# A change to a kernel

A Trainium2 kernel in Tile for eight cores. Each change is traced through the code before it is run; then its result is given, and at the end why.

## The inputs

From the reference program:

~~~python
kernel_name = 'mk_recurrent_d1_jaxref_r8_5aaa19'
_drawn_inputs = setup_float32
def setup_float32(seed: int=0):
    np.random.seed(seed)
    _w = jnp.asarray
    def _L0_attn_setup():
        import jax, jax.numpy as jnp
        import numpy as np
        KEY_DIM = 128
        SCALE = KEY_DIM ** (-0.5)
        key = jax.random.key(0)
        k1, k2, k3, k4 = jax.random.split(key, 4)
        B, S, E = (4, 256, 128)
        x = jax.random.normal(k1, (B, S, E), dtype=jnp.float32)
        WQ = jax.random.normal(k2, (KEY_DIM, E), dtype=jnp.float32) * E ** (-0.5)
        WK = jax.random.normal(k3, (KEY_DIM, E), dtype=jnp.float32) * E ** (-0.5)
        WV = jax.random.normal(k4, (KEY_DIM, E), dtype=jnp.float32) * E ** (-0.5)
        return {'x': x, 'WQ': WQ, 'WK': WK, 'WV': WV}
    _L0_attn_in = _L0_attn_setup()
    def _L0_ffn_setup():
        import jax, jax.numpy as jnp
        import numpy as np
        EPS = 1e-06
        N_EXPERTS = 8
        def _rms_norm(x, scale, eps=EPS):
            mean_sq = jnp.mean(x.astype(jnp.float32) ** 2, axis=-1, keepdims=True)
            s = scale.astype(jnp.float32) * jax.lax.rsqrt(mean_sq + eps)
            return x * s.astype(x.dtype)
        def _dist2(x, y):
            nx = jnp.sum(x ** 2, axis=-1)[..., :, None]
            ny = jnp.sum(y ** 2, axis=-1)[..., None, :]
            return nx + ny - 2.0 * (x @ y.T)
        key = jax.random.key(0)
        ks = jax.random.split(key, 5)
        dim, hidden, E = (128, 256, N_EXPERTS)
        x = jax.random.normal(ks[0], (4, 256, dim), dtype=jnp.float32)
        scale = jnp.ones((dim,), dtype=jnp.float32)
        centroids = jax.random.normal(ks[1], (E, dim), dtype=jnp.float32)
        up_w = jax.random.normal(ks[2], (E, dim, hidden * 2), dtype=jnp.float32) * dim ** (-0.5)
        down_w = jax.random.normal(ks[3], (E, hidden, dim), dtype=jnp.float32) * hidden ** (-0.5)
        return {'x': x, 'scale': scale, 'centroids': centroids, 'up_w': up_w, 'down_w': down_w}
    _L0_ffn_in = _L0_ffn_setup()
    _d = {'L0_attn_x': _L0_attn_in['x'], 'L0_attn_WQ': _L0_attn_in['WQ'], 'L0_attn_WK': _L0_attn_in['WK'], 'L0_attn_WV': _L0_attn_in['WV'], 'L0_ffn_scale': _L0_ffn_in['scale'], 'L0_ffn_centroids': _L0_ffn_in['centroids'], 'L0_ffn_up_w': _L0_ffn_in['up_w'], 'L0_ffn_down_w': _L0_ffn_in['down_w']}
    _x0 = _d['L0_attn_x']
    _d['L0_attn_x'] = jax.random.normal(jax.random.fold_in(jax.random.key(0), 1), (4, 512, 128), dtype=_x0.dtype)
    del _x0
    return _d
def setup_float32(seed=0):
    import zlib
    import numpy as np
    out = dict(_drawn_inputs(seed))
    spreads = {'L0_ffn_scale': (1.0, 0.2)}
    factors = {}
    for name, (base, spread) in spreads.items():
        noise = np.random.default_rng([zlib.crc32(name.encode()), seed]).standard_normal(out[name].shape)
        drawn = base * np.exp(spread * noise) if base else spread * noise
        out[name] = jnp.asarray(drawn.astype(out[name].dtype))
    for name, factor in factors.items():
        out[name] = (out[name] * factor).astype(out[name].dtype)
    return out
def setup_inputs():
    return {k: jnp.asarray(v).astype(jnp.bfloat16) for k, v in setup_float32(0).items()}
~~~

## The kernel

This version passes the check below.

~~~python
from contextlib import ExitStack
import concourse.bass as bass
import concourse.tile as tile
from concourse import mybir
from concourse.libnrt import PhysicalAddress
from concourse.replica_groups import get_dma_mask_from_physical
BF = mybir.dt.bfloat16
F32 = mybir.dt.float32
ALU = mybir.AluOpType
ACT = mybir.ActivationFunctionType
AX = mybir.AxisListType
NEG = -1.0e30
SCALE = 128.0 ** -0.5
def input_shard_spec():
    return {"L0_attn_x": (("core_a", "core_b"), None, None)}
def kernel(tc, ins, outs):
    nc = tc.nc
    x, out = ins["L0_attn_x"], outs[0]
    wq, wk, wv = ins["L0_attn_WQ"], ins["L0_attn_WK"], ins["L0_attn_WV"]
    scale, cent = ins["L0_ffn_scale"], ins["L0_ffn_centroids"]
    up, down = ins["L0_ffn_up_w"], ins["L0_ffn_down_w"]
    mm = nc.tensor.matmul
    dve, act, gp, pe = nc.vector, nc.scalar, nc.gpsimd, nc.tensor
    with ExitStack() as es:
        pool = es.enter_context(tc.sbuf_pool(name="sb", bufs=1))
        ps = es.enter_context(tc.psum_pool(name="ps", bufs=1))
        def sb(shape, dt, name):
            return pool.tile(shape, dt, name=name)
        def bank(tag, name, dt=F32):
            return ps.tile([128, 512 if dt == F32 else 1024], dt, name=name, tag=tag)
        def fl(ap):
            return ap.rearrange("p a b -> p (a b)")
        every = [sb([128, 8, 128], BF, f"every{i}") for i in range(2)]
        res = [sb([128, 128], BF, f"res{i}") for i in range(2)]
        with tc.manual_schedule():
            x_sb = sb([128, 4, 128], BF, "x_sb")
            cent_sb = sb([128, 128], BF, "cent_sb")
            sc_d = sb([128, 1], BF, "sc_d")
            wqk = sb([128, 2, 128], BF, "wqk")
            wv_sb = sb([128, 128], BF, "wv_sb")
            up_sb = sb([128, 8, 512], BF, "up_sb")
            dn_sb = sb([128, 8, 2, 128], BF, "dn_sb")
            one = sb([128, 128], BF, "one")
            dve.memset(one[:], 1.0)
            dve.memset(cent_sb[:], 0.0)
            nc.sync.dma_start(out=x_sb[:].rearrange("p (h q) e -> p h (q e)", q=2), in_=x.rearrange("b (h p q) e -> p (b h) (q e)", p=128, q=2))
            act.preload_act_table_set("natural_log_exp_and_others")
            act.dma_start(out=sc_d[:], in_=scale.rearrange("(d o) -> d o", o=1))
            nc.sync.dma_start(out=cent_sb[0:8, :], in_=cent[:, :])
            act.dma_start(out=wqk[:, 0, :], in_=wq[:, :])
            nc.sync.dma_start(out=wqk[:, 1, :], in_=wk[:, :])
            nc.sync.dma_start(out=wv_sb[:], in_=wv[:, :])
            nc.sync.dma_start(out=up_sb[:, 0:4], in_=up[0:4].rearrange("e d h -> d e h"))
            nc.sync.dma_start(out=up_sb[:, 4:8], in_=up[4:8].rearrange("e d h -> d e h"))
            nc.sync.dma_start(out=dn_sb[:], in_=down.rearrange("e (p k) d -> p e k d", k=2))
            zero = sb([128, 128], BF, "zero")
            dve.memset(zero[:], 0.0)
            mone = sb([128, 128], BF, "mone")
            dve.memset(mone[:], -1.0)
            hneg = sb([128, 128], BF, "hneg")
            dve.memset(hneg[:], -0.5)
            eps = sb([128, 1], F32, "eps")
            dve.memset(eps[:], 1e-11)
            mhalf = sb([128, 2], F32, "mhalf")
            dve.memset(mhalf[:], -0.5)
            vpar = dve.partition_id() % 2
            ident = sb([128, 128], BF, "ident")
            gp.affine_select(out=ident[:], in_=one[:], pattern=[[1, 128]], compare_op=ALU.is_equal, fill=0.0, base=0, channel_multiplier=-1)
            mS = sb([128, 3, 128], BF, "mS")
            for k, op in ((0, ALU.is_gt), (1, ALU.is_ge)):
                gp.affine_select(out=mS[:, k], in_=zero[:], pattern=[[-1, 128]], compare_op=op, fill=NEG, base=0, channel_multiplier=1)
            ident2 = sb([128, 128], BF, "ident2")
            gp.tensor_scalar(ident2[:], ident[:], 2.0, None, ALU.mult)
            scf = sb([128, 1], F32, "scf")
            gp.tensor_copy(scf[:], sc_d[:])
            own = lambda i: bass.ds(vpar + 2 * i, 1)
            xv = x_sb[:].rearrange("p (i q) d -> p i q d", q=2)
            fill_t = bank("P5", "fill")
            def warm(n, w=512):
                for _ in range(n):
                    mm(fill_t[:, 0:w].rearrange("p (a b) -> p a b", b=32), lhsT=one[:], rhs=one[:, 0:32].rearrange("p (a b) -> p a b", a=1).broadcast_to([128, w // 32, 32]), start=True, stop=True)
            warm(4)
            S = [bank(f"S{i}", f"S{i}") for i in range(2)]
            def prefill(i, q):
                c = 256 * i + 128 * q
                mm(S[i][:, c:c + 128], lhsT=ident[:], rhs=mS[:, 1 + q, :], start=(q == 0), stop=False, skip_group_check=True)
            dve.tensor_copy(mS[:, 2], mS[:, bass.ds(vpar, 1), :])
            for i in range(2):
                prefill(i, 0)
                prefill(i, 1)
            xl = sb([128, 4, 128], BF, "xl")
            st = sb([128, 4, 6], F32, "st")
            mv = sb([128, 4, 2], F32, "mv")
            chl = sb([128, 2, 8], BF, "chl")
            c2 = sb([128, 8], F32, "c2")
            sq = sb([128, 8], F32, "sq")
            shl = sb([128, 2, 8], BF, "shl")
            xoT = sb([128, 2, 128], BF, "xoT")
            lnv = sb([128, 2], F32, "lnv")
            rr = sb([128, 2], F32, "rr")
            nbx = sb([128, 2], F32, "nbx")
            ve = sb([128, 4], F32, "ve")
            rs = sb([128, 4], F32, "rs")
            nb = sb([128, 4], F32, "nb")
            w2 = sb([128, 2, 2, 8], F32, "w2")
            uw = sb([128, 2, 8], F32, "uw")
            lg = sb([128, 2, 8], F32, "lg")
            lmax = sb([128, 2, 1], F32, "lmax")
            oh = sb([128, 2, 8], BF, "oh")
            xr = sb([128, 2, 128], BF, "xr")
            xn = sb([128, 4, 128], BF, "xn")
            xrT = sb([128, 2, 128], BF, "xrT")
            xnT = sb([128, 4, 128], BF, "xnT")
            wvT = sb([128, 128], BF, "wvT")
            A = sb([128, 128], BF, "A")
            M = sb([128, 2, 4, 128], BF, "M")
            xre = sb([128, 2, 8, 128], BF, "xre")
            zT = sb([128, 256], BF, "zT")
            nm = sb([128, 2], F32, "nm")
            tiles = {"S0": S[0], "S1": S[1]}
            def pt(name, dt=F32):
                if name not in tiles:
                    tiles[name] = bank(tags[name], name, dt)
                return tiles[name]
            tg = sb([128, 2, 2, 128], F32, "tg")
            ug = sb([128, 2, 2, 128], F32, "ug")
            ac = sb([128, 2, 2, 128], BF, "ac")
            ae = sb([128, 2, 2, 8, 128], BF, "ae")
            gf = sb([128, 2, 128], BF, "gf")
            o_sb = sb([128, 2, 128], BF, "o_sb")
            rsum = sb([128, 2], F32, "rsum")
            rinv = sb([128, 2], F32, "rinv")
            pr = sb([128, 2, 4, 128], BF, "pr")
            pT = sb([128, 2, 4, 128], BF, "pT")
            uT = sb([128, 2, 128], BF, "uT")
            engines = {"A": act, "D": dve, "G": gp, "P": pe}
            def copy(eng, dst, src, scale=None):
                if eng is act:
                    act.activation(dst, src, ACT.Copy, scale=1.0 if scale is None else scale)
                elif scale is None:
                    eng.tensor_copy(dst, src)
                else:
                    eng.tensor_scalar(dst, src, scale, None, ALU.mult)
            def bn(e, j):
                dve.bn_stats(out=st[:, j], in_=x_sb[:, own(j), :] if j < 2 else xl[:, j])
            def agg(e, j):
                dve.bn_aggr(out=mv[:, j], in_=st[:, j])
            def take(e, h):
                dve.tensor_copy(xl[:, 2 * h:2 * h + 2].rearrange("p i (q d) -> p i q d", q=1), xv[:, :, bass.ds(vpar * -1 + 1 if h else vpar, 1), :])
            def var_eps(e, h):
                gp.tensor_scalar(ve[:, 2 * h:2 * h + 2], mv[:, 2 * h:2 * h + 2, 1], 1e-5, None, ALU.add)
            def var_pow(e, h):
                gp.tensor_tensor(rs[:, 2 * h:2 * h + 2], ve[:, 2 * h:2 * h + 2], mhalf[:], ALU.pow)
            def rms_ln(e):
                act.activation(lnv[:], mv[:, 0:2, 1], ACT.Ln, bias=eps[:], scale=1.0 + 1e-6)
            def rms_exp(e):
                act.activation(mv[:, 0:2, 1], lnv[:], ACT.Exp, scale=0.5)
            def rms_inv(e):
                if e is act:
                    act.activation(rr[:], lnv[:], ACT.Exp, scale=-0.5)
                else:
                    dve.reciprocal(rr[:], mv[:, 0:2, 1])
            def exp_table(e):
                act.preload_act_table_set("exp_and_others")
            def rms_bias(e):
                dve.scalar_tensor_tensor(nbx[:], mv[:, 0:2, 0], -1.0, rr[:], ALU.mult, ALU.mult)
            def norm_bias(e, h):
                dve.scalar_tensor_tensor(nb[:, 2 * h:2 * h + 2], mv[:, 2 * h:2 * h + 2, 0], -1.0, rs[:, 2 * h:2 * h + 2], ALU.mult, ALU.mult)
            def standardize(e, dst, j, r, b):
                if e is act:
                    act.activation(dst, xl[:, j], ACT.Identity, bias=b, scale=r)
                else:
                    e.tensor_scalar(dst, xl[:, j], mv[:, j, 0:1], r, ALU.subtract, ALU.mult)
            def rms(e, i):
                standardize(e, xr[:, i], i, rr[:, i:i + 1], nbx[:, i:i + 1])
            def norm(e, j):
                standardize(e, xn[:, j], j, rs[:, j:j + 1], nb[:, j:j + 1])
            first = set()
            def mm_part(tile, c, lhsT, rhs):
                mm(pt(tile)[:, c:c + 8], lhsT=lhsT, rhs=rhs, start=tile not in first, stop=True, skip_group_check=True)
                first.add(tile)
            def cent_t(e, k):
                pe.transpose(pt("p_c2" if k else "p_c", BF)[:, 0:8], cent_sb[:], ident[:, 0:8])
            def cent_hi(e):
                dve.tensor_tensor(chl[:, 0], pt("p_c")[:, 0:8], sc_d[:].broadcast_to([128, 8]), ALU.mult)
            def cent_full(e):
                dve.tensor_tensor(c2[:], pt("p_c")[:, 0:8], sc_d[:].broadcast_to([128, 8]), ALU.mult)
            def cent_lo(e):
                dve.tensor_tensor(chl[:, 1], c2[:], chl[:, 0], ALU.subtract)
            def sq_hi(e):
                act.activation(shl[:, 0], pt("p_c2")[:, 0:8], ACT.Square)
            def sq_full(e):
                act.activation(sq[:], pt("p_c2")[:, 0:8], ACT.Square)
            def sq_lo(e):
                e.tensor_tensor(shl[:, 1], sq[:], shl[:, 0], ALU.subtract)
            def sum_mm(e, k):
                mm_part("p_n", 0, mone[:], chl[:, k])
            def norm_mm(e, k):
                mm_part("p_n", 8, hneg[:], shl[:, k])
            def x_t(e, i):
                pe.transpose(pt("p_x", BF)[:, 128 * i:128 * i + 128], xl[:, i], ident[:])
            def x_tc(e):
                copy(e, fl(xoT[:]), pt("p_x")[:, 0:256])
            def logit_mm(e, k):
                for i in range(2):
                    mm_part("p_l", 8 * i, xoT[:, i], chl[:, k])
            def offsets(e):
                dve.tensor_tensor(w2[:], pt("p_n")[:, 0:16].rearrange("p (o s e) -> p o s e", o=1, s=2).broadcast_to([128, 2, 2, 8]), mv[:, 0:2].rearrange("p i (s o) -> p i s o", o=1).broadcast_to([128, 2, 2, 8]), ALU.mult)
            def offset(e):
                dve.tensor_tensor(uw[:], w2[:, :, 0], w2[:, :, 1], ALU.add)
            def logits(e):
                dve.tensor_tensor(lg[:], pt("p_l")[:, 0:16].rearrange("p (i e) -> p i e", i=2), uw[:], ALU.add)
            def gate_max(e):
                dve.tensor_reduce(lmax[:, :, 0], lg[:], AX.X, ALU.max)
            def one_hot(e):
                dve.tensor_tensor(oh[:], lg[:], lmax[:].broadcast_to([128, 2, 8]), ALU.is_ge)
            def norm_t(e, j):
                pe.transpose(pt("p_xo" if j < 2 else "p_xt", BF)[:, 128 * (j % 2):128 * (j % 2) + 128], xn[:, j], ident[:])
            def norm_tc(e, h):
                copy(e, xnT[:, h:4:2], pt("p_xt" if h else "p_xo")[:, 0:256].rearrange("p (j t) -> p j t", j=2))
            def rms_t(e, i):
                pe.transpose(pt("p_r", BF)[:, 128 * i:128 * i + 128], xr[:, i], ident[:])
            def rms_tc(e, i):
                copy(e, xrT[:, i], pt("p_r")[:, 128 * i:128 * i + 128], scf[:])
            def mask(e, i, e0):
                for x_ in range(e0, e0 + 4):
                    pe.transpose(pt(f"pm{i}", BF)[:, 128 * x_:128 * x_ + 128], oh[:, i, x_:x_ + 1].broadcast_to([128, 128]), ident[:])
            def mask_ps(i, e0, n):
                return pt(f"pm{i}")[:, 128 * e0:128 * (e0 + n)].rearrange("p (e t) -> p e t", e=n)
            def mask_c(e, i):
                copy(e, fl(M[:, i]), pt(f"pm{i}")[:, 512:1024])
            def masked_in(e, i, e0, n):
                dve.tensor_tensor(xre[:, i, e0:e0 + n], xrT[:, i:i + 1].broadcast_to([128, n, 128]), mask_ps(i, e0, n), ALU.mult)
            def up_proj(e, i, k, e0, n):
                h = pt(f"h{i}{k}")
                for x_ in range(e0, e0 + n):
                    for v in (1, 0):
                        mm(h[:, 128 * v:128 * v + 128], lhsT=up_sb[:, x_, 256 * v + k:256 * v + 256:2], rhs=xre[:, i, x_], start=(x_ == 0 and v == 1), stop=(x_ == 7), skip_group_check=True)
            def tanh_g(e, i, k):
                act.activation(tg[:, i, k], pt(f"h{i}{k}")[:, 128:256], ACT.Tanh, scale=0.5)
            def gate(e, i, k):
                dve.scalar_tensor_tensor(ug[:, i, k], tg[:, i, k], 1.0, pt(f"h{i}{k}")[:, 128:256], ALU.add, ALU.mult)
            def gated(e, i, k):
                dve.tensor_tensor(ac[:, i, k], ug[:, i, k], pt(f"h{i}{k}")[:, 0:128], ALU.mult)
            def masked_act(e, i, k, e0, n):
                e.tensor_tensor(ae[:, i, k, e0:e0 + n], ac[:, i, k:k + 1].broadcast_to([128, n, 128]), M[:, i, e0 - 4:e0 - 4 + n] if e0 >= 4 else mask_ps(i, e0, n), ALU.mult)
            def skip_add(e, i):
                mm(pt(f"py{i}")[:, 0:128], lhsT=ident2[:], rhs=xn[:, i], start=True, stop=False, skip_group_check=True)
            left = [16, 16]
            def down_proj(e, i, k, e0, n):
                for x_ in range(e0, e0 + n):
                    left[i] -= 1
                    mm(pt(f"py{i}")[:, 0:128], lhsT=ae[:, i, k, x_], rhs=dn_sb[:, x_, k], start=False, stop=(left[i] == 0), skip_group_check=True)
            def fill(e, w):
                warm(1, w)
            def qk(e):
                mm(pt("p_a")[:, 0:128], lhsT=wqk[:, 0], rhs=wqk[:, 1], start=True, stop=True)
            def qk_c(e):
                copy(e, A[:], pt("p_a")[:, 0:128])
            nk = (256, 512)
            def query(e):
                mm(pt("p_z")[:, 0:256].rearrange("p (i t) -> p i t", i=2), lhsT=A[:], rhs=xnT[:, 0:4:2], start=True, stop=True)
            def query_c(e):
                copy(e, zT[:], pt("p_z")[:, 0:256], SCALE)
            def scores(e, i):
                mm(S[i][:, 0:nk[i]], lhsT=zT[:, 128 * i:128 * i + 128], rhs=fl(xnT[:])[:, 0:nk[i]], start=False, stop=True, skip_group_check=True)
            def row_max(e, i):
                dve.tensor_reduce(nm[:, i:i + 1], S[i][:, 0:nk[i]], AX.X, ALU.max, negate=True)
            def softmax_exp(e, i):
                act.activation(fl(pr[:, i])[:, 0:nk[i]], S[i][:, 0:nk[i]], ACT.Exp, bias=nm[:, i:i + 1], accum_out=rsum[:, i:i + 1])
            def recip(e, i):
                dve.reciprocal(rinv[:, i:i + 1], rsum[:, i:i + 1])
            def prob_t(e, i):
                for j in range(2 * i + 2):
                    pe.transpose(pt(f"pp{i}", BF)[:, 128 * j:128 * j + 128], pr[:, i, j], ident[:])
            def prob_tc(e, i):
                copy(e, fl(pT[:, i])[:, 0:nk[i]], pt(f"pp{i}")[:, 0:nk[i]])
            def mix(e, i):
                for j in range(2 * i + 2):
                    mm(pt(f"pu{i}")[:, 0:128], lhsT=xn[:, (0, 2, 1, 3)[j]], rhs=pT[:, i, j], start=(j == 0), stop=(j == 2 * i + 1))
            def mix_c(e, i):
                copy(e, uT[:, i], pt(f"pu{i}")[:, 0:128])
            def value_t(e):
                pe.transpose(pt("p_wv", BF)[:, 0:128], wv_sb[:], ident[:])
            def value_tc(e):
                copy(e, wvT[:], pt("p_wv")[:, 0:128])
            def attend(e, i):
                mm(pt(f"po{i}")[:, 0:128], lhsT=uT[:, i], rhs=wvT[:], start=True, stop=True)
            def attend_c(e, i):
                copy(e, o_sb[:, i], pt(f"po{i}")[:, 0:128], rinv[:, i:i + 1])
            def silu(e, i):
                act.activation(gf[:, i], pt(f"py{i}")[:, 0:128], ACT.Silu, scale=0.5)
            def gate_out(e, i):
                dve.tensor_tensor(gf[:, i], gf[:, i], o_sb[:, i], ALU.mult)
            def add_x(e, i):
                dve.tensor_tensor(res[i][:], gf[:, i], xl[:, i], ALU.add)
            tags = dict(item.split(":") for item in """
                p_c2:P0 p_c:P1 p_x:P2 p_n:P3 p_a:P1 p_l:P0 p_wv:P3 p_r:P1 pm0:P5 p_xo:P0 pm1:P2 h00:P3 h01:P1 p_xt:P0 p_z:P4
                h10:P0 py0:P4 pp0:S0 h11:P1 pp1:P3 py1:S0 pu0:P0 pu1:P3 po0:P0 po1:P3
            """.split())
            order = """
                bn(1)D fill(224)P cent_t(1)P bn(0)D cent_t(0)P take(0)D sq_hi()A agg(1)D agg(0)D cent_hi()D sq_full()A
                cent_full()D take(1)D sq_lo()D cent_lo()D bn(2)D fill(224)P x_t(1)P var_eps(0)G rms_ln()A rms_exp()A x_t(0)P
                bn(3)D x_tc()A norm_mm(0)P var_pow(0)G sum_mm(0)P fill(256)P norm_mm(1)P sum_mm(1)P rms_inv()A rms(0)G qk()P
                qk_c()A offsets()D agg(2)D fill(288)P logit_mm(0)P offset()D rms(1)D exp_table()A logit_mm(1)P logits()D
                agg(3)D gate_max()D value_t()P value_tc()A var_eps(1)G var_pow(1)G one_hot()D fill(288)P rms_t(1)P fill(384)P
                rms_t(0)P norm(0)D norm(1)D rms_tc(0)D rms_tc(1)A mask(0,0)P mask(0,4)P masked_in(0,0,2)D norm(2)G norm_t(1)P
                norm_t(0)P mask(1,4)P mask(1,0)P up_proj(0,0,0,2)P masked_in(0,2,2)D up_proj(0,1,0,2)P norm(3)D norm_tc(0)A
                masked_in(0,4,4)D mask_c(0)D norm_t(3)P mask_c(1)A query()P up_proj(0,1,2,2)P masked_in(1,0,4)D
                masked_in(1,4,4)D query_c()A norm_t(2)P norm_tc(1)A up_proj(0,0,2,2)P up_proj(0,1,4,4)P scores(0)P
                tanh_g(0,1)A row_max(0)D up_proj(0,0,4,4)P tanh_g(0,0)A gate(0,1)D gated(0,1)D gate(0,0)D up_proj(1,0,0,4)P
                scores(1)P row_max(1)D skip_add(0)P softmax_exp(0)A masked_act(0,1,6,2)G recip(0)D up_proj(1,0,4,4)P
                prob_t(0)P up_proj(1,1,0,4)P up_proj(1,1,4,4)P tanh_g(1,0)A softmax_exp(1)A gated(0,0)D prob_tc(0)A
                masked_act(0,1,4,2)G gate(1,0)D masked_act(0,0,6,2)D gated(1,0)D prob_t(1)P masked_act(0,1,0,4)D
                masked_act(0,0,4,2)G down_proj(0,0,6,2)P skip_add(1)P tanh_g(1,1)A prob_tc(1)A recip(1)D masked_act(0,0,0,4)D
                mix(0)P down_proj(0,1,6,2)P down_proj(0,0,4,2)P gate(1,1)D masked_act(1,0,4,2)G down_proj(0,1,4,2)P mix_c(0)D
                gated(1,1)D silu_table()A masked_act(1,1,0,4)D masked_act(1,1,4,2)D down_proj(1,0,4,2)P mix(1)P attend(0)P
                down_proj(0,1,0,4)P masked_act(1,0,6,2)G down_proj(1,0,6,2)P down_proj(0,0,0,4)P down_proj(1,1,4,2)P
                masked_act(1,1,6,2)G mix_c(1)A down_proj(1,1,6,2)P down_proj(1,1,0,4)P silu(0)A attend_c(0)D attend(1)P
                attend_c(1)A masked_act(1,0,0,4)D gate_out(0)D down_proj(1,0,0,4)P silu(1)A add_x(0)D gate_out(1)D add_x(1)D
            """
            def silu_table(e):
                act.preload_act_table(ACT.Silu)
            steps = {f.__name__: f for f in (bn, agg, take, var_eps, var_pow, rms_ln, rms_exp, rms_inv, exp_table, rms_bias, norm_bias, standardize, rms, norm, cent_t, cent_hi, cent_full, cent_lo, sq_hi, sq_full, sq_lo, sum_mm, norm_mm, x_t, x_tc, logit_mm, offsets, offset, logits, gate_max, one_hot, norm_t, norm_tc, rms_t, rms_tc, mask, mask_c, masked_in, up_proj, tanh_g, gate, gated, masked_act, skip_add, down_proj, fill, qk, qk_c, query, query_c, scores, row_max, softmax_exp, recip, prob_t, prob_tc, mix, mix_c, value_t, value_tc, attend, attend_c, silu, gate_out, add_x, silu_table)}
            for item in order.split():
                name, rest = item.split("(")
                args, eng = rest.split(")")
                steps[name](engines[eng], *[int(a) for a in args.split(",") if a])
        ov = out.rearrange("b (i p q) e -> i p b (q e)", p=128, i=2)
        with tc.collective(replica_groups=[list(range(8))], shared_outs=[t[:] for t in every], sems=2) as cc:
            for arm in tc.SwitchCoreId([mybir.EngineType.Pool, mybir.EngineType.SP], n=128):
                lgc = arm.logical
                base = lgc - lgc % 8
                r = lgc % 8
                k = int(arm)
                chip = range(k - k % 8, k - k % 8 + 8)
                dst = [q for q in chip if PhysicalAddress.from_phys(q).to_logical() == base][0]
                pa = PhysicalAddress.from_phys(dst)
                mask = get_dma_mask_from_physical(k, dst)
                n = sum(bin(get_dma_mask_from_physical(q, dst)).count("1") for q in chip)
                for i in range(2):
                    cc.remote_dma(every[i][:, r, :], res[i][:], remote_sem=cc.sems[i], pid=pa.pnc, routing_id=pa.rid, dma_engine_mask=mask)
                if r == 0:
                    for i in range(2):
                        cc.wait_inc(cc.sems[i], n, acquire=[every[i][:]])
                        nc.sync.dma_start(out=ov[i], in_=every[i][:].rearrange("p (b q) e -> p b (q e)", b=4))
~~~

## The check

Each version is built for the chip and then run in the instruction-level simulator with its race detector on. The run must end, and the outputs must be finite and agree with the reference within bounds. A version can fail by a data race, a semaphore race, a deadlock, NaN or inf, wrong values, a read of memory that it has not written, or a refusal by the build. The simulator fills memory that was never written with NaN and refuses most reads of bytes that still belong to an earlier tile. Tile gives a tile its slot at its first write; tiles of one tag take their slots in the order in which the code first writes them, while other ready work may be reordered; a deadlock over slots is found when the kernel is built.

## Change 1, to the kernel above

~~~diff
--- before.py
+++ after.py
@@ -295,29 +295,30 @@
             def add_x(e, i):
                 dve.tensor_tensor(res[i][:], gf[:, i], xl[:, i], ALU.add)
             tags = dict(item.split(":") for item in """
-                p_c2:P0 p_c:P1 p_x:P2 p_n:P3 p_a:P1 p_l:P0 p_wv:P3 p_r:P1 pm0:P5 p_xo:P0 pm1:P2 h00:P3 h01:P1 p_xt:P0 p_z:P4
-                h10:P0 py0:P4 pp0:S0 h11:P1 pp1:P3 py1:S0 pu0:P0 pu1:P3 po0:P0 po1:P3
+                p_c:P0 p_c2:P1 p_x:P2 p_n:P3 p_a:P0 p_l:P1 p_r:P3 p_wv:P1 pm0:P2 p_xo:P5 pm1:P4 h01:P3 h00:P5 p_z:P0 p_xt:P1
+                h11:P1 py0:P5 h10:P0 pp0:S0 pp1:P3 py1:S1 pu0:S0 po0:S0 pu1:P0 po1:P0
             """.split())
             order = """
-                bn(1)D fill(224)P cent_t(1)P bn(0)D cent_t(0)P take(0)D sq_hi()A agg(1)D agg(0)D cent_hi()D sq_full()A
-                cent_full()D take(1)D sq_lo()D cent_lo()D bn(2)D fill(224)P x_t(1)P var_eps(0)G rms_ln()A rms_exp()A x_t(0)P
-                bn(3)D x_tc()A norm_mm(0)P var_pow(0)G sum_mm(0)P fill(256)P norm_mm(1)P sum_mm(1)P rms_inv()A rms(0)G qk()P
-                qk_c()A offsets()D agg(2)D fill(288)P logit_mm(0)P offset()D rms(1)D exp_table()A logit_mm(1)P logits()D
-                agg(3)D gate_max()D value_t()P value_tc()A var_eps(1)G var_pow(1)G one_hot()D fill(288)P rms_t(1)P fill(384)P
-                rms_t(0)P norm(0)D norm(1)D rms_tc(0)D rms_tc(1)A mask(0,0)P mask(0,4)P masked_in(0,0,2)D norm(2)G norm_t(1)P
-                norm_t(0)P mask(1,4)P mask(1,0)P up_proj(0,0,0,2)P masked_in(0,2,2)D up_proj(0,1,0,2)P norm(3)D norm_tc(0)A
-                masked_in(0,4,4)D mask_c(0)D norm_t(3)P mask_c(1)A query()P up_proj(0,1,2,2)P masked_in(1,0,4)D
-                masked_in(1,4,4)D query_c()A norm_t(2)P norm_tc(1)A up_proj(0,0,2,2)P up_proj(0,1,4,4)P scores(0)P
-                tanh_g(0,1)A row_max(0)D up_proj(0,0,4,4)P tanh_g(0,0)A gate(0,1)D gated(0,1)D gate(0,0)D up_proj(1,0,0,4)P
-                scores(1)P row_max(1)D skip_add(0)P softmax_exp(0)A masked_act(0,1,6,2)G recip(0)D up_proj(1,0,4,4)P
-                prob_t(0)P up_proj(1,1,0,4)P up_proj(1,1,4,4)P tanh_g(1,0)A softmax_exp(1)A gated(0,0)D prob_tc(0)A
-                masked_act(0,1,4,2)G gate(1,0)D masked_act(0,0,6,2)D gated(1,0)D prob_t(1)P masked_act(0,1,0,4)D
-                masked_act(0,0,4,2)G down_proj(0,0,6,2)P skip_add(1)P tanh_g(1,1)A prob_tc(1)A recip(1)D masked_act(0,0,0,4)D
-                mix(0)P down_proj(0,1,6,2)P down_proj(0,0,4,2)P gate(1,1)D masked_act(1,0,4,2)G down_proj(0,1,4,2)P mix_c(0)D
-                gated(1,1)D silu_table()A masked_act(1,1,0,4)D masked_act(1,1,4,2)D down_proj(1,0,4,2)P mix(1)P attend(0)P
-                down_proj(0,1,0,4)P masked_act(1,0,6,2)G down_proj(1,0,6,2)P down_proj(0,0,0,4)P down_proj(1,1,4,2)P
-                masked_act(1,1,6,2)G mix_c(1)A down_proj(1,1,6,2)P down_proj(1,1,0,4)P silu(0)A attend_c(0)D attend(1)P
-                attend_c(1)A masked_act(1,0,0,4)D gate_out(0)D down_proj(1,0,0,4)P silu(1)A add_x(0)D gate_out(1)D add_x(1)D
+                fill(224)P cent_t(0)P bn(1)D bn(0)D take(0)D agg(1)D agg(0)D cent_t(1)P sq_full()A fill(224)P x_t(1)P
+                var_eps(0)G var_pow(0)G cent_full()D sq_hi()A fill(128)P norm_mm(0)P cent_hi()D rms_ln()A x_t(0)P take(1)D
+                sq_lo()D cent_lo()D sum_mm(0)P rms_exp()A bn(3)D fill(96)P norm_mm(1)P rms_inv()D sum_mm(1)P offsets()D qk()P
+                rms_bias()D x_tc()A fill(288)P logit_mm(0)P logit_mm(1)P rms(0)A fill(512)P fill(128)P rms_t(0)P offset()D
+                bn(2)D logits()D rms(1)G norm_bias(0)D gate_max()D value_t()P rms_t(1)P agg(3)D agg(2)D var_eps(1)G
+                var_pow(1)G norm(1)A rms_tc(0)A one_hot()D mask(0,0)P mask(0,4)P norm(0)D norm_t(0)P norm_t(1)P mask(1,0)P
+                rms_tc(1)A masked_in(0,0,2)D value_tc()D masked_in(0,2,2)D mask(1,4)P norm(2)D norm_tc(0)A up_proj(0,1,0,2)P
+                masked_in(0,4,4)D up_proj(0,0,0,2)P up_proj(0,0,2,2)P masked_in(1,0,4)D qk_c()A query()P query_c()D
+                exp_table()A norm_t(2)P up_proj(0,1,2,2)P norm(3)G norm_t(3)P up_proj(0,0,4,4)P up_proj(0,1,4,4)P tanh_g(0,0)A
+                norm_tc(1)D mask_c(0)A masked_in(1,4,4)D gate(0,0)D tanh_g(0,1)A scores(0)P up_proj(1,1,0,4)P row_max(0)D
+                gated(0,0)D masked_act(0,0,6,2)G gate(0,1)D scores(1)P mask_c(1)A softmax_exp(0)A up_proj(1,1,4,4)P
+                tanh_g(1,1)A row_max(1)D skip_add(0)P recip(0)D gated(0,1)D up_proj(1,0,0,4)P prob_t(0)P softmax_exp(1)A
+                up_proj(1,0,4,4)P prob_t(1)P prob_tc(0)A skip_add(1)P gate(1,1)D masked_act(0,1,4,2)D gated(1,1)D
+                masked_act(0,0,4,2)G mix(0)P masked_act(0,1,0,4)D masked_act(1,1,6,2)D down_proj(0,1,4,2)P down_proj(0,0,4,2)P
+                masked_act(0,0,0,4)D masked_act(0,1,6,2)G tanh_g(1,0)A down_proj(0,1,0,4)P gate(1,0)D masked_act(1,1,4,2)G
+                down_proj(0,0,6,2)P down_proj(0,0,0,4)P mix_c(0)D prob_tc(1)A down_proj(0,1,6,2)P silu_table()A attend(0)P
+                gated(1,0)D mix(1)P mix_c(1)A down_proj(1,1,6,2)P masked_act(1,1,0,4)D down_proj(1,1,0,4)P
+                masked_act(1,0,0,4)D down_proj(1,0,0,4)P down_proj(1,1,4,2)P attend_c(0)D attend(1)P silu(0)A
+                masked_act(1,0,6,2)D masked_act(1,0,4,2)G recip(1)D attend_c(1)A gate_out(0)D add_x(0)D down_proj(1,0,4,2)P
+                down_proj(1,0,6,2)P silu(1)A norm_bias(1)D gate_out(1)D add_x(1)D
             """
             def silu_table(e):
                 act.preload_act_table(ACT.Silu)
~~~

### Trace

1. The diff, hunk by hunk.
   - `tags`: every PSUM tile except `h01` (P3), `p_x` (P2), `p_n` (P3), `pp0` (S0) and `pp1` (P3) gets a new tag. The lists become P0: p_c, p_a, p_z, h10, pu1, po1. P1: p_c2, p_l, p_wv, p_xt, h11. P2: p_x, pm0. P3: p_n, p_r, h01, pp1. P4: pm1. P5: fill_t, p_xo, h00, py0. S0: S0, pp0, pu0, po0. S1: S1, py1.
   - `order`: every step moves. Engines change for some: `sq_lo()` stays D, `rms_inv()D`, `rms(0)A`, `rms(1)G`, `norm(1)A`, `norm(2)D`, `norm(3)G`, `value_tc()D`, `query_c()D`, `norm_tc(1)D`, `rms_tc(0)A`, `rms_tc(1)A`, several `masked_act`. `rms_bias()D`, `norm_bias(0)D` and `norm_bias(1)D` are called now. The fills get new widths. No semaphore, shape or SBUF tile changes.

2. Space. Eight tags of one 2 KiB bank each make 16 KiB per partition, all of PSUM, as before. The `BF` tiles are 1024 × 2 bytes, also one bank. This closes.

3. Tag P0: does any tile start before its predecessor's last access in code order? `cent_t(0)P` writes p_c; readers are `cent_full()D` and `cent_hi()D`. `qk()P` writes p_a after both; `qk_c()A` is the only reader. `query()P` follows `qk_c()A` directly; `query_c()D` reads p_z. `up_proj(1,0,0,4)P` opens h10 later; its readers are `tanh_g(1,0)A`, `gate(1,0)D`, `gated(1,0)D`. `mix(1)P` stands right after `gated(1,0)D`, and `attend(1)P` after `mix_c(1)A`. No overlap.

4. Tag P1: p_c2 is read by `sq_full()A` and `sq_hi()A`, both before `logit_mm(0)P`. p_l ends at `logits()D`; `value_t()P` is after it. p_wv ends at `value_tc()D`; `norm_t(2)P` is after it. p_xt ends at `norm_tc(1)D`; `up_proj(1,1,0,4)P` is after it. No overlap.

5. Tags P2, P3, P4. p_x ends at `x_tc()A`, before `mask(0,0)P`. p_n ends at `offsets()D`, before `rms_t(0)P`. p_r ends at `rms_tc(1)A`, before `up_proj(0,1,0,2)P`. h01 ends at `gated(0,1)D`, before `prob_t(1)P` opens pp1. pm1 is alone in P4, so its late read in `masked_act(1,0,0,4)D` meets no successor; pm0's late read `masked_act(0,0,0,4)D` likewise has none in P2.

6. Tag P5: is there a fill after p_xo takes the slot of `fill_t`? The last fills are `fill(512)P fill(128)P` before `rms_t(0)P`; `norm_t(0)P` comes much later, and no fill stands after it. p_xo ends at `norm_tc(0)A`, before `up_proj(0,0,0,2)P`. h00 ends at `gated(0,0)D`, before `skip_add(0)P`. Closed.

7. Tags S0 and S1. S0 is prefilled, then `scores(0)P`, `row_max(0)D`, `softmax_exp(0)A`; `prob_t(0)P` is after these. `prob_tc(0)A` precedes `mix(0)P`; `mix_c(0)D` precedes `attend(0)P`. S1 ends at `softmax_exp(1)A`, before `skip_add(1)P`. So every slot wait points backward in the code. All engines keep code order and every data producer found below also stands earlier, so no cycle can form.

8. Does the centroid chain still feed its readers? `sq_full` and `sq_hi` write `sq` and `shl[:,0]` before `sq_lo()D`. `cent_full` and `cent_hi` precede `cent_lo()D`. p_n: `norm_mm(0)P` is first, with `start=tile not in first`, so it clears the bank's bits and writes columns 8 to 15. `sum_mm(0)P` then finds clear bits in columns 0 to 7 and overwrites; the second calls accumulate. The Trainium skill's PSUM page gives this as the working idiom for groups in one bank with disjoint columns. p_l behaves alike for columns 0 and 8.

9. `rms_exp` overwrites the variance in `mv[:, 0:2, 1]`. Does `var_eps(0)G` still get the raw variance? It stands before `rms_exp()A`, so the tracked write-after-read edge keeps it. `rms_ln()A` also precedes. `rms_inv()D` takes the branch `dve.reciprocal(rr[:], mv[:, 0:2, 1])`, which needs the overwritten value; it stands after `rms_exp()A`. `offsets()D` wants mean and rms, and also stands after it.

10. `rms(0)A` is a new path: `bias=b, scale=r` with `nbx` and `rr`. `rms_bias()D` writes `nbx = -mean*rr` before it. The result x·rr − mean·rr equals (x − mean)·rr of the other branch. `norm(1)A` uses `nb[:,1:2]` and `rs`; `norm_bias(0)D` and `var_pow(0)G` stand before it. Both operands are F32 [128,1] in SBUF, which ACTIVATE takes. Identity runs under the ln/exp set; the skill lists identity among the cheap fillers of every set. `norm_bias(1)D` writes `nb[:,2:4]`, read by nobody, from ready operands.

11. Statistics: `bn(3)D` and `bn(2)D` read `xl[:,3]` and `xl[:,2]` after `take(1)D`. `agg(3)D agg(2)D` precede `var_eps(1)G`, and `norm(2)D`, `norm(3)G` follow `var_pow(1)G`. `rms(1)G` needs `rr`, ready. All GpSimd steps touch SBUF only: `masked_act` on G is called with e0 of 4 or 6, so it takes `M` and not PSUM.

12. Experts. `masked_in(0,0,2)`, `(0,2,2)`, `(0,4,4)` precede the up projections of the same experts; `masked_in(1,0,4)` and `(1,4,4)` precede those of i=1, where `up_proj(1,1,4,4)P` comes well after. Each h tile starts with expert 0, v=1. `mask_c(0)A` precedes the first `masked_act(0,0,6,2)G`; `mask_c(1)A` precedes `masked_act(1,1,6,2)D`.

13. Down projections, i=0: (1,4,2), (0,4,2), (1,0,4), (0,6,2), (0,0,4), (1,6,2) sum to 16 with each expert and half once. `left[0]` reaches 0 at the last. i=1: (1,6,2), (1,0,4), (0,0,4), (1,4,2), (0,4,2), (0,6,2) also 16. Each `ae` piece is written earlier: for example `masked_act(0,1,6,2)G` before `down_proj(0,1,6,2)P`, and `masked_act(1,0,4,2)G` before `down_proj(1,0,4,2)P`. `silu(0)` and `silu(1)` follow their last parts.

14. Attention: `query()P` needs `A` (`qk_c()A`) and `xnT[:,0:4:2]` (`norm_tc(0)A`), both before. `scores(0)P` needs `xnT[1]`, from `norm_tc(1)D` before. `attend(0)P` has `wvT` from `value_tc()D`. `attend_c(1)A` needs `rinv[:,1]`; `recip(1)D` stands just before. `gate_out(1)D` follows both `silu(1)A` and `attend_c(1)A`.

15. Table sets: Tanh and Exp run after `exp_table()A`, with `tanh_g(1,0)A` the last of them before `silu_table()A`; only Copy and Silu follow. Ln and both Exp of `rms` precede `exp_table`. Each set contains what runs under it.

16. Bank sharing in time: pm0 is read by `mask_c(0)A` and by DVE, h tiles by ACT and DVE. Tile serializes same-bank pairs of engines, so no unordered pair arises. DVE steps have one PSUM input each: `gated` reads `ug` from SBUF, `masked_act` reads `ac` from SBUF.

17. No fault was found. The riskiest new access is `norm_t(0)P` taking P5 from the warm-up tile, closed by the last `fill(128)P` before `rms_t(0)P`; next is `rms(0)A` reading `nbx`, closed by `rms_bias()D`. The forecast is a pass, with a small doubt left for the Identity activation with pointer scale and bias.

Verdict before the run: it passes the check (chance of passing: 92 in 100).

### Result

The version passed the check.

## Why change 1 passed

A near version read memory that it had not written, or went out of bounds:

~~~text
concourse.bass_interp.WorkerFailure: Worker process crashed during simulation: 1 (exit code 1), 2 (exit code 1), 3 (exit code 1), 4 (exit code 1), 5 (exit code 1), 6 (exit code 1), 7 (exit code 1), 8 (exit code 1)
Worker 1 raised RuntimeError: Attempt to read data for sbuf tensor o_sb_197 (id: 59) accessed memory that's uninitialized
(The other workers' errors are in this exception's `raised`, and on stderr.)
~~~

From that version to this one:

~~~diff
--- before.py
+++ after.py
@@ -296,27 +296,28 @@
                 dve.tensor_tensor(res[i][:], gf[:, i], xl[:, i], ALU.add)
             tags = dict(item.split(":") for item in """
-                p_c2:P0 p_c:P1 p_x:P2 p_n:P3 p_a:P1 p_l:P0 p_xo:P3 p_wv:P0 py0:P2 p_r:P4 pm0:P1 pm1:P5 p_z:P3 h01:P0 h00:P4
-                p_xt:P3 h11:P3 pp0:S0 h10:P4 pu0:S0 pp1:S1 po0:P1 py1:S0 pu1:P4 po1:P2
+                p_c:P0 p_c2:P1 p_x:P2 p_n:P3 p_a:P0 p_l:P1 p_r:P3 p_wv:P1 pm0:P2 p_xo:P5 pm1:P4 h01:P3 h00:P5 p_z:P0 p_xt:P1
+                h11:P1 py0:P5 h10:P0 pp0:S0 pp1:P3 py1:S1 pu0:S0 po0:S0 pu1:P0 po1:P0
             """.split())
             order = """
-                bn(0)D fill(224)P cent_t(1)P sq_full()A bn(1)D take(0)D cent_t(0)P sq_hi()A fill(224)P x_t(0)P agg(1)D x_t(1)P
-                agg(0)D norm_mm(0)P var_eps(0)G cent_full()D cent_hi()D rms_ln()A sum_mm(0)P var_pow(0)G rms_exp()A take(1)D
-                sq_lo()D fill(192)P norm_mm(1)P cent_lo()D sum_mm(1)P x_tc()A bn(3)D bn(2)D offsets()D agg(3)D qk()P offset()D
-                norm(0)D fill(288)P logit_mm(0)P rms_inv()A logit_mm(1)P logits()D fill(448)P norm_t(0)P agg(2)D gate_max()D
-                one_hot()D value_t()P skip_add(0)P norm(1)D rms(0)G rms_t(0)P qk_c()A mask(0,4)P rms(1)D rms_tc(0)D norm_t(1)P
-                exp_table()A mask(0,0)P var_eps(1)G var_pow(1)G norm(2)G norm_tc(0)D value_tc()A masked_in(0,0,2)D
-                masked_in(0,2,2)D mask(1,0)P masked_in(0,4,4)D rms_t(1)P mask(1,4)P norm(3)D rms_tc(1)A query()P
-                up_proj(0,1,0,2)P up_proj(0,1,2,2)P up_proj(0,0,0,2)P query_c()A norm_t(2)P norm_t(3)P up_proj(0,0,2,2)P
-                masked_in(1,0,4)D masked_in(1,4,4)D mask_c(0)A mask_c(1)D up_proj(0,0,4,4)P norm_tc(1)A scores(0)P row_max(0)D
-                tanh_g(0,0)A up_proj(0,1,4,4)P up_proj(1,1,0,4)P scores(1)P gate(0,0)D up_proj(1,1,4,4)P gated(0,0)D
-                tanh_g(0,1)A gate(0,1)D softmax_exp(0)A masked_act(0,0,4,2)G tanh_g(1,1)A prob_t(0)P masked_act(0,0,6,2)D
-                prob_tc(0)A up_proj(1,0,0,4)P up_proj(1,0,4,4)P mix(0)P gated(0,1)D masked_act(0,1,6,2)G row_max(1)D
-                gate(1,1)D down_proj(0,0,4,2)P softmax_exp(1)A masked_act(0,1,4,2)G tanh_g(1,0)A recip(0)D
-                masked_act(0,0,0,4)D down_proj(0,1,6,2)P prob_t(1)P gated(1,1)D masked_act(1,1,6,2)G mix_c(0)A
-                masked_act(0,1,0,4)D down_proj(0,0,6,2)P down_proj(0,1,4,2)P attend(0)P silu_table()A masked_act(1,1,4,2)D
-                skip_add(1)P down_proj(1,1,4,2)P gate(1,0)D attend_c(0)A prob_tc(1)D down_proj(0,0,0,4)P down_proj(1,1,6,2)P
-                gated(1,0)D down_proj(0,1,0,4)P masked_act(1,1,0,4)D masked_act(1,0,0,4)D recip(1)D mix(1)P
-                down_proj(1,1,0,4)P silu(0)A down_proj(1,0,0,4)P masked_act(1,0,4,2)D down_proj(1,0,4,2)P masked_act(1,0,6,2)G
-                gate_out(0)D down_proj(1,0,6,2)P silu(1)A mix_c(1)D attend(1)P add_x(0)D gate_out(1)D add_x(1)D
+                fill(224)P cent_t(0)P bn(1)D bn(0)D take(0)D agg(1)D agg(0)D cent_t(1)P sq_full()A fill(224)P x_t(1)P
+                var_eps(0)G var_pow(0)G cent_full()D sq_hi()A fill(128)P norm_mm(0)P cent_hi()D rms_ln()A x_t(0)P take(1)D
+                sq_lo()D cent_lo()D sum_mm(0)P rms_exp()A bn(3)D fill(96)P norm_mm(1)P rms_inv()D sum_mm(1)P offsets()D qk()P
+                rms_bias()D x_tc()A fill(288)P logit_mm(0)P logit_mm(1)P rms(0)A fill(512)P fill(128)P rms_t(0)P offset()D
+                bn(2)D logits()D rms(1)G norm_bias(0)D gate_max()D value_t()P rms_t(1)P agg(3)D agg(2)D var_eps(1)G
+                var_pow(1)G norm(1)A rms_tc(0)A one_hot()D mask(0,0)P mask(0,4)P norm(0)D norm_t(0)P norm_t(1)P mask(1,0)P
+                rms_tc(1)A masked_in(0,0,2)D value_tc()D masked_in(0,2,2)D mask(1,4)P norm(2)D norm_tc(0)A up_proj(0,1,0,2)P
+                masked_in(0,4,4)D up_proj(0,0,0,2)P up_proj(0,0,2,2)P masked_in(1,0,4)D qk_c()A query()P query_c()D
+                exp_table()A norm_t(2)P up_proj(0,1,2,2)P norm(3)G norm_t(3)P up_proj(0,0,4,4)P up_proj(0,1,4,4)P tanh_g(0,0)A
+                norm_tc(1)D mask_c(0)A masked_in(1,4,4)D gate(0,0)D tanh_g(0,1)A scores(0)P up_proj(1,1,0,4)P row_max(0)D
+                gated(0,0)D masked_act(0,0,6,2)G gate(0,1)D scores(1)P mask_c(1)A softmax_exp(0)A up_proj(1,1,4,4)P
+                tanh_g(1,1)A row_max(1)D skip_add(0)P recip(0)D gated(0,1)D up_proj(1,0,0,4)P prob_t(0)P softmax_exp(1)A
+                up_proj(1,0,4,4)P prob_t(1)P prob_tc(0)A skip_add(1)P gate(1,1)D masked_act(0,1,4,2)D gated(1,1)D
+                masked_act(0,0,4,2)G mix(0)P masked_act(0,1,0,4)D masked_act(1,1,6,2)D down_proj(0,1,4,2)P down_proj(0,0,4,2)P
+                masked_act(0,0,0,4)D masked_act(0,1,6,2)G tanh_g(1,0)A down_proj(0,1,0,4)P gate(1,0)D masked_act(1,1,4,2)G
+                down_proj(0,0,6,2)P down_proj(0,0,0,4)P mix_c(0)D prob_tc(1)A down_proj(0,1,6,2)P silu_table()A attend(0)P
+                gated(1,0)D mix(1)P mix_c(1)A down_proj(1,1,6,2)P masked_act(1,1,0,4)D down_proj(1,1,0,4)P
+                masked_act(1,0,0,4)D down_proj(1,0,0,4)P down_proj(1,1,4,2)P attend_c(0)D attend(1)P silu(0)A
+                masked_act(1,0,6,2)D masked_act(1,0,4,2)G recip(1)D attend_c(1)A gate_out(0)D add_x(0)D down_proj(1,0,4,2)P
+                down_proj(1,0,6,2)P silu(1)A norm_bias(1)D gate_out(1)D add_x(1)D
             """
             def silu_table(e):
~~~

One step is easily lost when the whole `order` string is rewritten: the string is the only caller of these functions, so an omitted item runs no code and the loop over `order` does not reject it. This version calls `attend_c(0)D` and then, near the end, `recip(1)D attend_c(1)A`, which write `o_sb[:, 0]` and `o_sb[:, 1]`; `gate_out(0)D` and `gate_out(1)D` read them afterwards.

The near version calls `attend_c(0)A` but has no `attend_c(1)` anywhere. Its tail is `mix_c(1)D attend(1)P add_x(0)D gate_out(1)D add_x(1)D`, so the matmul result in `po1` is never copied out, and `gate_out(1)` reads the half of `o_sb` that nobody wrote. That is the message: `sbuf tensor o_sb_197` "accessed memory that's uninitialized". The message names the tensor, not the instruction; the code leaves only `gate_out(1)` as the reader without a writer.

The rule comes from the check and the message: most reads need an earlier write to those bytes through the same tile, and Tile's ordering cannot supply a write that is never issued. The new tags also hold: each successor on a shared PSUM tag starts after the previous tile's last reader in code order.

On a chip. No chip run of this version is shown, and a pass in the simulator leaves that open.

The trace in hindsight. The forecast was right. Step 14 decided it: `attend_c(1)A` stands after `recip(1)D` and before `gate_out(1)D`.

Step 1 is false in "except `h01` (P3)": `h01` moves from P1 to P3, while `h10` (P0) and `h11` (P1) keep theirs. It also lists `rms_tc(1)A` as an engine change; it was already A. Nor does every step move or every fill get a new width: `add_x(1)D` is last in both versions, and the first two fills stay at 224.

Step 15 is false in "both Exp of `rms`": only `rms_exp()A` runs an Exp there, because `rms_inv()D` takes the `dve.reciprocal` branch.

The pass settles, for the simulator, the doubt over Identity with pointer scale and bias in `rms(0)A` and `norm(1)A`.

To carry over. When a schedule held as a string of calls is rewritten, list every step with its arguments and confirm that each half of every buffer a later step reads still has its producer call, as `attend_c(1)` for `o_sb[:, 1]`, before that reader.
